# A change to a kernel

A Trainium2 kernel in raw Bass. Each change is traced through the code before it is run; then its result is given, and at the end why.

## The inputs

From the reference program:

~~~python
kernel_name = 'mk_gnn_preln_d1_gnn_r8_d8cb73'
_drawn_inputs = setup_inputs
def setup_inputs(seed: int=0):
    np.random.seed(seed)
    _w = jnp.asarray
    def _rec_inputs():
        import jax
        import jax.numpy as jnp
        _gk = jax.random.key(seed)
        x = -0.0001006 + 1 * jax.random.normal(jax.random.fold_in(_gk, 1), (12500, 48), jnp.float32)
        src = jax.random.randint(jax.random.fold_in(_gk, 2), (400000,), 0, 12500, jnp.int32)
        dst = jnp.minimum((12500 * jax.random.uniform(jax.random.fold_in(_gk, 3), (400000,)) ** 2.0).astype(jnp.int32), 99999)
        _o = jnp.argsort(dst, stable=True)
        src = src[_o]
        dst = dst[_o]
        edge_attr_32 = 0.000189758 + 1.00013 * jax.random.normal(jax.random.fold_in(_gk, 11), (400000, 32), jnp.float32)
        return (x, src, dst, edge_attr_32)
    x, src, dst, edge_attr_32 = _rec_inputs()
    def _L0_gnn_setup():
        import jax, jax.numpy as jnp
        import numpy as np
        N_NODES = 12500
        key = jax.random.key(seed)
        k1, k2, k3, k4, k5, k6 = jax.random.split(key, 6)
        node_dim, edge_dim, hidden = (48, 32, 128)
        E = 200000
        x = jax.random.normal(k1, (N_NODES, node_dim), dtype=jnp.float32)
        edge_index = jax.random.randint(k2, (2, E), 0, N_NODES, dtype=jnp.int64)
        edge_attr = jax.random.normal(k3, (E, edge_dim), dtype=jnp.float32)
        in_dim = 2 * node_dim + edge_dim
        s1 = 1.0 / np.sqrt(in_dim)
        s2 = 1.0 / np.sqrt(hidden)
        W1 = jax.random.uniform(k4, (in_dim, hidden), minval=-s1, maxval=s1, dtype=jnp.float32)
        b1 = jax.random.uniform(k5, (hidden,), minval=-s1, maxval=s1, dtype=jnp.float32)
        W2 = jax.random.uniform(k6, (hidden, node_dim), minval=-s2, maxval=s2, dtype=jnp.float32)
        b2 = jnp.zeros((node_dim,), dtype=jnp.float32)
        return {'x': x, 'edge_index': edge_index, 'edge_attr': edge_attr, 'W1': W1, 'b1': b1, 'W2': W2, 'b2': b2}
    _L0_gnn_all = _L0_gnn_setup()
    _L0_gnn_in = {k: v for k, v in _L0_gnn_all.items() if k in ('W1', 'b1', 'W2', 'b2')}
    del _L0_gnn_all
    return {'x': x, 'src': src, 'dst': dst, 'edge_attr_32': edge_attr_32, 'L0_gnn_W1': _L0_gnn_in['W1'], 'L0_gnn_b1': _L0_gnn_in['b1'], 'L0_gnn_W2': _L0_gnn_in['W2'], 'L0_gnn_b2': _L0_gnn_in['b2']}
def setup_inputs(seed=0):
    import zlib
    import numpy as np
    out = dict(_drawn_inputs(seed))
    spreads = {'L0_gnn_b2': (0.0, 0.1)}
    factors = {}
    for name, (base, spread) in spreads.items():
        noise = np.random.default_rng([zlib.crc32(name.encode()), seed]).standard_normal(out[name].shape)
        drawn = base * np.exp(spread * noise) if base else spread * noise
        out[name] = jnp.asarray(drawn.astype(out[name].dtype))
    for name, factor in factors.items():
        out[name] = (out[name] * factor).astype(out[name].dtype)
    return out
~~~

## The kernel

This version passes the check below. Parts that the changes do not touch are left out, as marked.

~~~python
from contextlib import ExitStack
import concourse.bass as bass
from concourse import mybir
F32 = mybir.dt.float32
I32 = mybir.dt.int32
F32R = mybir.dt.float32r
ALU = mybir.AluOpType
ACT = mybir.ActivationFunctionType
AX = mybir.AxisListType
ds = bass.ds
P = 128
BANK = 512
TILES = 4
SLOTS = 4
WIN = 48
EPS = 1e-5
PAD_NODE = 64
PERIOD = 16
BLOCKS = 9
RUN_PARTS = (6, 5)
RUN_BLOCKS = (5, 4)
PARTS = sum(RUN_PARTS)
LOW_BITS = 12
SPLIT_BITS = 6
WORD_SHIFT = 12
FIELD_SHIFT = 24
FIELD_MARK = 1 << FIELD_SHIFT + SPLIT_BITS - 1
HT_SLOTS = 4
EARLY = 16
EARLY_A = 32
EARLY_B = 8
EARLY_C = 24
FOLD = 4
LEAD = 4
STEP_TILES = (3, 3)
ROUND = len(STEP_TILES)
ROUND_TILES = sum(STEP_TILES)
LEAD_TILES = LEAD // ROUND * ROUND_TILES
GATHER_TILES = PERIOD // ROUND * ROUND_TILES
CYCLE_TILES = GATHER_TILES + TILES
CYCLES = 58
EXTRA = 14
EXTRA_TILES = EXTRA // ROUND * ROUND_TILES
PAD_TILES = 5
COUNT_PIECES = PERIOD
ALL_TILES = EARLY * TILES + LEAD_TILES + CYCLES * CYCLE_TILES - TILES + EXTRA_TILES
def gnn(nc, x_rows, x_main, x_last, x_t, src_t, src_p, dst_t, dst_n, edge_t, w1, b1, w2, b2, out_t):
    feat, n_nodes = x_t.shape
    edge_feat, edge_cols = edge_t.shape
    hidden = w1.shape[1]
    n_tiles = edge_cols // P
    e_cols = TILES * P
    cycles = CYCLES
    groups = EARLY + LEAD + cycles * (PERIOD + 1) - 1 + EXTRA
    true_tiles = n_tiles - PAD_TILES
    n_edges = true_tiles * P
    items = cycles - 1
    fetched = LEAD + cycles * PERIOD + EXTRA
    early_tiles = EARLY * TILES
    p_cols = items * e_cols // P
    span = BLOCKS * P
    whole = feat * 2 // 3
    words = feat + whole
    runs = TILES * len(RUN_PARTS)
    full = n_nodes // P
    last = n_nodes - full * P
    node_tiles = full + 1
    padded = node_tiles * P
    chunk_tiles, units = 14, 7
    chunks = node_tiles // chunk_tiles
    e_row = 64
    k_rows = e_row + edge_feat
    h_rows = 2 * feat + 1
    late = 16
    late_groups = late + 2
    front = n_nodes * 95 // 100
    pieces = 5
    front_piece = front // pieces
    gen_cols, gen_k = 500, 5
    rounds = n_nodes // (gen_cols * gen_k)
    assert hidden == P and 0 < last < P and feat == WIN and k_rows <= P
    assert chunks * chunk_tiles == node_tiles and chunk_tiles == 2 * units
    assert n_tiles == ALL_TILES and cycles > EARLY + 5
    assert BLOCKS * PARTS >= node_tiles and RUN_PARTS[0] * words <= BANK and 2 * runs == PERIOD
    assert sum(RUN_BLOCKS) == BLOCKS
    assert PERIOD == 4 * SLOTS and LEAD == SLOTS and early_tiles == EARLY_A + EARLY_B + EARLY_C
    assert rounds * gen_cols * gen_k == n_nodes and front_piece * pieces == front
    a_table = nc.dram_tensor("a_table", [padded, hidden], F32).ap()
    b_table = nc.dram_tensor("b_table", [padded, hidden], F32).ap()
    dst_row = nc.dram_tensor("dst_row", [P, n_tiles], F32).ap()
    key_row = nc.dram_tensor("key_row", [P, p_cols], F32).ap()
    base_row = nc.dram_tensor("base_row", [1, groups], F32).ap()
    ctx = ExitStack()
    with ctx:
        def sb(name, shape, dt=F32):
            return ctx.enter_context(nc.sbuf_tensor(name, shape, dt))
        def sem(name):
            return ctx.enter_context(nc.semaphore(name))
        nodes = sb("nodes", [P, padded])
        src_sb = sb("src_sb", [P, n_tiles], I32)
        dst_sb = sb("dst_sb", [P, n_tiles], I32)
        dst_rel = sb("dst_rel", [P, n_tiles])
        gath = sb("gath", [P, SLOTS, TILES, hidden])
        lhs = sb("lhs", [k_rows, SLOTS, e_cols])
# ... lines 105 to 109 left out
        sums_p = sb("sums_p", [P, WIN])
        idx = sb("idx", [P, SLOTS, TILES], I32)
        work = sb("work", [P, node_tiles * feat])
        h_tab = sb("h_tab", [P, BLOCKS * PARTS, words], F32R)
# ... lines 114 to 152 left out
        win_at = 2 * half_stage
        slot_cols = [STEP_TILES[u % ROUND] * P for u in range(SLOTS)]
        slot_at = [win_at + sum(slot_cols[0:u]) for u in range(SLOTS)]
        dst_bc = [nodes[e_row:e_row + WIN, slot_at[u]:slot_at[u] + slot_cols[u]] for u in range(SLOTS)]
# ... lines 157 to 171 left out
        early_parts = ((early_b, 0, EARLY_B), (early_a[:, 0:16, :], EARLY_B, 16), (early_a[:, 16:32, :], EARLY_B + 16, 16),
                       (early_c[:, 0:12, :], EARLY_B + EARLY_A, 12), (early_c[:, 12:24, :], EARLY_B + EARLY_A + 12, 12))
        held = EARLY_B + EARLY_A + 12
        p_dst_bc = nodes[e_row:e_row + WIN, 0:e_cols]
        dst_nat = dst_rel[:]
        gen_oh = h_tab[:].rearrange("p q f -> p (q f)")[:, 0:gen_k * gen_cols].rearrange("p (k c) -> p k c", k=gen_k)
        x_sb = work[:].rearrange("p (j f) -> p j f", f=feat)
        x_sb_i = x_sb.bitcast(I32)
        at = 0
        def part(cols):
            nonlocal at
            at += cols
            assert at <= node_tiles * feat
            return work[:, at - cols:at]
        p_hot = p_hot_sb[:, 0:2 * BLOCKS * P].rearrange("p (b i e) -> p b i e", b=2, i=BLOCKS)
        p_key = part(e_cols)
        assert e_cols <= chunk_tiles * feat
        p_sel = part(2 * PARTS * words).rearrange("p (b w j) -> p b w j", b=2, j=PARTS)
        p_words = part(TILES * words).rearrange("p (t w) -> p t w", t=TILES)
        p_words_i = p_words.bitcast(I32)
        p_low = part(TILES * whole).rearrange("p (t w) -> p t w", t=TILES).bitcast(I32)
        p_bits = part(TILES * whole).rearrange("p (t w) -> p t w", t=TILES).bitcast(I32)
        p_h_i = p_h[:].bitcast(I32)
        p_above = part((PARTS + 1) * TILES).rearrange("p (j t) -> p j t", t=TILES)
        p_mask = part(PARTS * TILES).rearrange("p (j t) -> p j t", t=TILES)
        p_lhs = part(e_cols)
        p_r = part(e_cols).rearrange("p (t h) -> p t h", t=TILES)
        p_onehot = part(TILES * WIN).rearrange("p (t w) -> p t w", t=TILES)
        inside = sq_sb[:].rearrange("p t f -> p (t f)").rearrange("p (b c) -> p b c", b=2)
        gen_z = gath[:, 0, 0, :]
        gen_b = gath[:, 1, 0, :]
        gen_a = gath[:, 2, 0, :]
        gen_zt = gath[:, 3, 0, :]
        ps = ctx.enter_context(nc.psum_tensor("ps", [P, 8, BANK], F32))
        ps_ab = ps[:, 0:4, :].rearrange("p s (j w) -> p s j w", j=2)
        ps_ht = ps[0:2 * feat, 4:6, 0:2 * P]
        ps_z = ps[:, 0:2, :]
        ps_sum = ps[:, 2, 0:FOLD * WIN]
        ps_out = ps[:, 3, 0:FOLD * WIN]
        ps_end = ps[:, 5, 0:FOLD * WIN]
        ps_sum_p = ps[:, 2, FOLD * WIN:(FOLD + 1) * WIN]
        ps_out_p = ps[0:feat, 3, FOLD * WIN:(FOLD + 1) * WIN]
        ps_cov = ps[0:1, 4, 0:1]
        ps_run = ps[:, 4:6, 0:RUN_PARTS[0] * words]
        ps_p = ps[:, 6, :]
        iota_ps = ps[:, 7, 0:WIN]
        key_iota_ps = ps[:, 7, WIN:WIN + BLOCKS]
        stores = ((0, 3), (3, 7))
        store_of = [k for k, (u0, u1) in enumerate(stores) for _ in range(u0, u1)]
        x_first, x_second, x_rest = sem("x_first"), sem("x_second"), sem("x_rest")
        x_tail, xt_in, pads_zero = sem("x_tail"), sem("xt_in"), sem("pads_zero")
        w_in, we_in, w2_in = sem("w_in"), sem("we_in"), sem("w2_in")
        dst_in, dst_nat_in, src_in = sem("dst_in"), sem("dst_nat_in"), sem("src_in")
        dst_float, dst_row_stored = sem("dst_float"), sem("dst_row_stored")
        tail_zero, ident_zero, ident_ready = sem("tail_zero"), sem("ident_zero"), sem("ident_ready")
        ones_ready, iota_ready, iota_copied = sem("ones_ready"), sem("iota_ready"), sem("iota_copied")
        base_step, base_ready, base_stored, base_spread = sem("base_step"), sem("base_ready"), sem("base_stored"), sem("base_spread")
        rel_ready, wide_ready = sem("rel_ready"), sem("wide_ready")
        first_ready, inside_step = sem("first_ready"), sem("inside_step")
        cov_summed, flag_ready = sem("cov_summed"), sem("flag_ready")
        settled_step, settled_ready = sem("settled_step"), sem("settled_ready")
        stat_step, var_ready, std_ready, rstd_ready = sem("stat_step"), sem("var_ready"), sem("std_ready"), sem("rstd_ready")
        h_ready, h_turned, ht_ready = sem("h_ready"), sem("h_turned"), sem("ht_ready")
        prod_ready, ab_ready = sem("prod_ready"), sem("ab_ready")
        b_stored = [[sem(f"b_stored{k}_{b}") for b in range(2)] for k in range(len(stores))]
        a_stored = [[sem(f"a_stored{k}_{b}") for b in range(2)] for k in range(len(stores))]
        idx_ready, hot_ready, hott_ready = sem("idx_ready"), sem("hot_ready"), sem("hott_ready")
        gathered = [sem(f"gathered{u}") for u in range(SLOTS)]
        loaded = [sem(f"loaded{u}") for u in range(SLOTS)]
        dst_loaded = [sem(f"dst_loaded{u}") for u in range(SLOTS)]
        z_lead, z_added, r_ready = sem("z_lead"), sem("z_added"), sem("r_ready")
        summed, sums_copied, b2_ready = sem("summed"), sem("sums_copied"), sem("b2_ready")
        end_folded, out_added = sem("end_folded"), sem("out_added")
        out_stored = sem("out_stored")
        g_idx_in, g_e_in, g_gathered = sem("g_idx_in"), sem("g_e_in"), sem("g_gathered")
        g_z, g_step, g_r, g_turned, g_rt = sem("g_z"), sem("g_step"), sem("g_r"), sem("g_turned"), sem("g_rt")
        g_prod, g_msg, g_hot, g_sum, g_acc = sem("g_prod"), sem("g_msg"), sem("g_hot"), sem("g_sum"), sem("g_acc")
        key_step, key_stored = sem("key_step"), sem("key_stored")
        hi_ready, lo_ready, wide_zero, w_hi_ready, w_lo_ready = sem("hi_ready"), sem("lo_ready"), sem("wide_zero"), sem("w_hi_ready"), sem("w_lo_ready")
        p_key_in, p_loaded, p_dst_in = sem("p_key_in"), sem("p_loaded"), sem("p_dst_in")
        p_hot_ready, p_above_ready, p_mask_ready = sem("p_hot_ready"), sem("p_above_ready"), sem("p_mask_ready")
        p_picked, p_h_ready, p_lhs_ready = sem("p_picked"), sem("p_h_ready"), sem("p_lhs_ready")
        p_dst_hot, p_dst_hot_t, p_r_ready = sem("p_dst_hot"), sem("p_dst_hot_t"), sem("p_r_ready")
        p_b2_ready, p_copied = sem("p_b2_ready"), sem("p_copied")
        p_out_added = sem("p_out_added")
        early_in, early_step, early_var = sem("early_in"), sem("early_step"), sem("early_var")
        early_rows = [sem(f"early_rows{q}") for q in range(5)]
        early_std, early_rstd, early_ready = sem("early_std"), sem("early_rstd"), sem("early_ready")
        early_kept = sem("early_kept")
        pack_step, packed, words_kept = sem("pack_step"), sem("packed"), sem("words_kept")
        ident_copied = sem("ident_copied")
        unpack_step, p_unpacked = sem("unpack_step"), sem("p_unpacked")
        waited = sem("waited")
        a_rows = a_table.rearrange("(j p) h -> p j h", p=P)
        b_rows = b_table.rearrange("(j p) h -> p j h", p=P)
        dst_flat = dst_row.rearrange("p t -> (p t)").unsqueeze(0)
        key_flat = key_row.rearrange("p t -> (p t)").unsqueeze(0)
        def group_of(k, it):
            if k < LEAD:
                return EARLY + k
            k -= LEAD
            c = min(k // PERIOD, cycles - 1)
            return EARLY + LEAD + c * (PERIOD + 1) + k - c * PERIOD + it * (PERIOD + 1)
        def step_tiles(k):
            return STEP_TILES[k % ROUND]
        def within(k):
            return k // ROUND * ROUND_TILES + sum(STEP_TILES[0:k % ROUND])
        def tile_of(k, it):
            if k < LEAD:
                return early_tiles + within(k)
            k -= LEAD
            c = min(k // PERIOD, cycles - 1)
            return early_tiles + LEAD_TILES + c * CYCLE_TILES + within(k - c * PERIOD) + it * CYCLE_TILES
        def p_tile(c, it):
            return early_tiles + LEAD_TILES + GATHER_TILES + (c + it) * CYCLE_TILES
        kinds = 2 + 3 * ROUND
        def by_kind(rows):
            a, b = early_tiles, early_tiles + LEAD_TILES
            c = b + (cycles - 1) * CYCLE_TILES
            early = rows[:, 0:a].rearrange("p (g t) -> p g t", t=TILES)
            lead = rows[:, a:b].rearrange("p (j t) -> p j t", t=ROUND_TILES)
            whole = rows[:, b:c].rearrange("p (c t) -> p c t", t=CYCLE_TILES)
            steps = whole[:, :, 0:GATHER_TILES].rearrange("p c (j t) -> p c j t", t=ROUND_TILES)
            last = rows[:, c:c + GATHER_TILES + EXTRA_TILES].rearrange("p (j t) -> p j t", t=ROUND_TILES)
            ends = [(sum(STEP_TILES[0:h]), sum(STEP_TILES[0:h + 1])) for h in range(ROUND)]
            return ([early, whole[:, :, GATHER_TILES:]] + [lead[:, :, t0:t1] for t0, t1 in ends]
                    + [steps[:, :, :, t0:t1] for t0, t1 in ends] + [last[:, :, t0:t1] for t0, t1 in ends])
        def bases_by_kind(row):
            a, b = EARLY, EARLY + LEAD
            c = b + (cycles - 1) * (PERIOD + 1)
            lead = row[:, a:b].rearrange("p (j h) -> p j h", h=ROUND)
            whole = row[:, b:c].rearrange("p (c g) -> p c g", g=PERIOD + 1)
            steps = whole[:, :, 0:PERIOD].rearrange("p c (j h) -> p c j h", h=ROUND)
            last = row[:, c:groups].rearrange("p (j h) -> p j h", h=ROUND)
            return ([row[:, 0:a], whole[:, :, PERIOD]] + [lead[:, :, h] for h in range(ROUND)]
                    + [steps[:, :, :, h] for h in range(ROUND)] + [last[:, :, h] for h in range(ROUND)])
        def fills(k, it):
            return k // SLOTS + 1 + PERIOD // SLOTS * it
        def p_group(c, it):
            return EARLY + LEAD + PERIOD + (c + it) * (PERIOD + 1)
        def place_p(c, it):
            return 2 * c + 1 + 2 * it if c < EARLY else c + EARLY + it
        def place_e(c, it):
            return 2 * c + 2 * it
        def step_summed(c, j, it):
            return (c + it) * PERIOD + j + LEAD - 2
        def z_summed(k, it):
            return it * PERIOD + k - 1
        def fold_summed(k, it):
            return it * PERIOD + k // FOLD * FOLD + FOLD + 1
        block = ctx.enter_context(nc.Block())
        @block.sync
        def _(sp):
# ... lines 325 to 346 left out
            def load_edges(k, it, first):
                u = k % SLOTS
                if not first and k < SLOTS + 3:
                    sp.wait_ge(z_lead, k - SLOTS + 1)
                elif not first:
                    sp.wait_ge(summed, z_summed(k - SLOTS, it))
                cols = step_tiles(k) * P
                sp.dma_start(dst_bc[u], dst_flat[:, ds(tile_of(k, it) * P, cols)].partition_broadcast(WIN)
                             ).then_inc(dst_loaded[u], 16)
                sp.dma_start(lhs[e_row:k_rows, u, 0:cols], edge_t[:, ds(tile_of(k, it) * P, cols)]).then_inc(loaded[u], 16)
            def load_key(c, it, first=False):
                n = c + it
                if not first:
                    sp.wait_ge(p_hot_ready, TILES * n)
                sp.dma_start(p_key, key_flat[:, ds(n * e_cols, e_cols)].partition_broadcast(P)).then_inc(p_key_in, 16)
# ... lines 362 to 389 left out
            def load_a(k, it):
                g, u = group_of(k, it), k % SLOTS
                base = sp.value_load(base_i[0:1, ds(g, 1)], min_val=0, max_val=n_nodes - WIN)
                sp.dma_start(rhs[0:WIN, u, :], a_table[ds(base, WIN), :]).then_inc(loaded[u], 16)
# ... lines 394 to 404 left out
            def load_tail(g, tile, z_before):
                if z_before is not None:
                    sp.wait_ge(summed, z_before)
                sp.dma_start(p_dst_bc, dst_flat[:, ds(tile * P, e_cols)].partition_broadcast(WIN)).then_inc(p_dst_in, 16)
                sp.dma_start(p_lhs[feat:e_row, :], edge_t[0:edge_feat // 2, ds(tile * P, e_cols)]).then_inc(p_loaded, 16)
                sp.dma_start(p_lhs[e_row + WIN:P, :], edge_t[edge_feat // 2:edge_feat, ds(tile * P, e_cols)]
                             ).then_inc(p_loaded, 16)
                base = sp.value_load(base_i[0:1, ds(g, 1)], min_val=0, max_val=n_nodes - WIN)
                sp.dma_start(rhs_p[e_row:e_row + WIN, :], a_table[ds(base, WIN), :]).then_inc(p_loaded, 16)
# ... lines 414 to 435 left out
                sp.dma_start(out_sb[:, b * half_stage:(b + 1) * half_stage], x_t[:, b * half_stage:(b + 1) * half_stage]
                             ).then_inc(xt_in, 16)
            sp.wait_ge(words_kept, chunks)
            cycle(0, 0, first=True)
            cycle(1, 0)
            with sp.Fori(0, EARLY - 2) as it:
                cycle(2, it)
            cycle(EARLY, 0)
            cycle(EARLY + 1, 0)
            with sp.Fori(0, cycles - 4 - EARLY) as it:
                cycle(EARLY + 2, it)
            cycle(cycles - 2, 0, more=False)
            cycle(cycles - 1, 0, final=True, more=False)
            sp.wait_ge(flag_ready, 1)
            outside = sp.value_load(flag[0:1, 0:1], min_val=0, max_val=n_edges)
            with sp.If(outside > 0):
                sp.wait_ge(out_added, fetched)
                sp.wait_ge(p_out_added, items + EARLY)
                def load_tile(t):
                    sp.dma_start(gen_idx[:, 0:1], src_t[:, ds(t, 1)], allow_slow_non_contiguous=True).then_inc(g_idx_in, 16)
                    sp.dma_start(gen_idx[:, 1:2], dst_t[:, ds(t, 1)], allow_slow_non_contiguous=True).then_inc(g_idx_in, 16)
                    sp.dma_start(lhs[e_row:k_rows, 1, 0:P], edge_t[:, ds(t * P, P)]).then_inc(g_e_in, 16)
                load_tile(0)
                with sp.Fori(1, true_tiles) as t:
                    sp.wait_ge(g_acc, t * rounds)
                    sp.sem_inc(waited)
                    load_tile(t)
                sp.wait_ge(g_acc, true_tiles * rounds)
            with sp.Else():
                sp.wait_ge(out_added, fetched)
                sp.wait_ge(p_out_added, items + EARLY)
            sp.dma_start(out_t[:, front:n_nodes], out_sb[:, front:n_nodes]).then_inc(out_stored, 16)
            front_settled = sp.value_load(settled[0:1, 0:1], min_val=0, max_val=1)
            with sp.If(front_settled < 1):
                for k in range(pieces):
                    part = slice(k * front_piece, (k + 1) * front_piece)
                    sp.dma_start(out_t[:, part], out_sb[:, part]).then_inc(out_stored, 16)
            with sp.Else():
                sp.nop()
            sp.wait_ge(out_stored, 16 * (pieces + 1))
        @block.gpsimd
        def _(pool):
            nc.gpsimd.memset(x_sb[:, full, :], 0.0).then_inc(tail_zero, 1)
            nc.gpsimd.memset(ident[:], 0.0).then_inc(ident_zero, 1)
            pool.wait_ge(ident_zero, 1)
            nc.gpsimd.affine_select(out=ident[:], in_=ident[:], compare_op=ALU.not_equal, fill=1.0, base=0,
                                    pattern=[[-1, P]], channel_multiplier=1).then_inc(ident_ready, 1)
            nc.gpsimd.memset(ones_col[:], 1.0).then_inc(ones_ready, 1)
            nc.gpsimd.iota(iota_gen[:, 0:WIN], [[1, WIN]], base=0, channel_multiplier=0,
                           allow_small_or_imprecise_dtypes=True).then_inc(iota_ready, 1)
            nc.gpsimd.iota(iota_part[:], [[0, 1]], base=0, channel_multiplier=1,
                           allow_small_or_imprecise_dtypes=True).then_inc(iota_ready, 1)
            nc.gpsimd.iota(key_iota[:], [[P, BLOCKS]], base=0, channel_multiplier=1,
                           allow_small_or_imprecise_dtypes=True).then_inc(iota_ready, 1)
            nc.gpsimd.iota(part_from[:], [[span, PARTS + 1]], base=0, channel_multiplier=0,
                           allow_small_or_imprecise_dtypes=True).then_inc(iota_ready, 1)
            pool.wait_ge(early_in, 16)
            for q, (rows, first, count) in enumerate(early_parts):
                for t in range(count):
                    pool.indirect_dma_start(rows[:, t, :], None, x_rows, bass.IndirectOffsetOnAxis(
                        ap=src_sb[:, first + t:first + t + 1], axis=0)).then_inc(early_rows[q], 16)
            for k in range(len(stores)):
                pool.wait_ge(b_stored[k][0], 16 * ((chunks + 1) // 2))
                pool.wait_ge(b_stored[k][1], 16 * (chunks // 2))
            def gather_group(k, it):
                s, u = it * PERIOD + k, k % SLOTS
                pool.wait_ge(idx_ready, s + 1)
                pool.sem_inc(waited)
                for t in range(step_tiles(k)):
                    pool.indirect_dma_start(
                        gath[:, u, t, :], None, b_table,
                        bass.IndirectOffsetOnAxis(ap=idx[:, u, t:t + 1], axis=0)).then_inc(gathered[u], 16)
            for k in range(LEAD):
                if k == SLOTS - 1:
                    pool.wait_ge(early_ready, 1)
                gather_group(k, 0)
            with pool.Fori(0, cycles) as it:
                for k in range(LEAD, LEAD + PERIOD):
                    gather_group(k, it)
            for k in range(fetched - EXTRA, fetched):
                gather_group(k, 0)
            nc.gpsimd.iota(iota_gen[:, WIN:gen_cols], [[1, gen_cols - WIN]], base=WIN, channel_multiplier=0,
                           allow_small_or_imprecise_dtypes=True).then_inc(iota_ready, 1)
            nc.gpsimd.iota(gen_off[:], [[gen_cols, gen_k]], base=0, channel_multiplier=0,
                           allow_small_or_imprecise_dtypes=True).then_inc(iota_ready, 1)
            pool.wait_ge(flag_ready, 1)
            outside = pool.value_load(flag[0:1, 0:1], min_val=0, max_val=n_edges)
            with pool.If(outside > 0):
                pool.wait_ge(summed, fetched)
                with pool.Fori(0, true_tiles) as t:
                    pool.wait_ge(g_idx_in, 32 * (t + 1))
                    pool.sem_inc(waited)
                    pool.indirect_dma_start(gen_b, None, b_table, bass.IndirectOffsetOnAxis(
                        ap=gen_idx[:, 0:1], axis=0)).then_inc(g_gathered, 16)
                    pool.indirect_dma_start(gen_a, None, a_table, bass.IndirectOffsetOnAxis(
                        ap=gen_idx[:, 1:2], axis=0)).then_inc(g_gathered, 16)
            with pool.Else():
                pool.nop()
        @block.scalar
        def _(act):
            def root(c):
                act.wait_ge(var_ready, c + 1)
                nc.scalar.activation(stat[:, 3, :], stat[:, 2, :], ACT.Sqrt).then_inc(std_ready, 1)
            def keep_hi(c):
                act.wait_ge(h_ready, c + 1)
                if c >= 2:
                    act.wait_ge(h_turned, (c - 1) * units)
                nc.scalar.copy(h_pair[:, c % 2, :, 0:feat], x_sb[:, c * chunk_tiles:(c + 1) * chunk_tiles, :]).then_inc(hi_ready, 1)
            def keep_words(c):
                part = slice(c * chunk_tiles, (c + 1) * chunk_tiles)
                act.wait_ge(packed, c + 1)
                nc.scalar.copy(h_tab[:, part, 0:feat], x_sb[:, part, :])
                nc.scalar.copy(h_tab[:, part, feat:words], pack_low[c % 2].rearrange("p (j w) -> p j w", w=whole)
                               ).then_inc(words_kept, 1)
            def take_ht(n):
                act.wait_ge(h_turned, n + 1)
                if n >= HT_SLOTS:
                    act.wait_ge(prod_ready, n - HT_SLOTS + 1)
                nc.scalar.copy(h_t[0:2 * feat, n % HT_SLOTS, :], ps_ht[:, n % 2, :]).then_inc(ht_ready, 1)
            def take_ab(c, u):
                act.wait_ge(prod_ready, c * units + u + 1)
                if c >= 2:
                    act.wait_ge(b_stored[store_of[u]][c % 2], 16 * (c // 2))
                    act.wait_ge(a_stored[store_of[u]][c % 2], 16 * (c // 2))
                nc.scalar.copy(ab_stage[:, c % 2, 2 * u:2 * u + 2, :, :].rearrange("p j t h -> p j (t h)"),
                               ps_ab[:, (c * units + u) % 4, :, :]).then_inc(ab_ready, 1)
            act.dma_start(src_sb[:, 0:early_tiles], src_t[:, 0:early_tiles]).then_inc(early_in, 16)
            act.wait_ge(ident_ready, 1)
            nc.scalar.copy(ident_r[:], ident[:]).then_inc(ident_copied, 1)
            root(0)
            act.wait_ge(w_in, 80)
            nc.scalar.copy(w_ab[:, 0, :, :], w_raw[:]).then_inc(w_hi_ready, 1)
            keep_hi(0)
            take_ht(0)
            for c in range(chunks):
                for u in range(units):
                    if u == 1 and c + 1 < chunks:
                        root(c + 1)
                    if u == 3 and c + 1 < chunks:
# ... lines 575 to 580 left out
                    if c == chunks - 1 and u == 0:
                        act.wait_ge(src_in, 32)
                        for s in range(SLOTS):
                            nc.scalar.copy(idx[:, s, 0:step_tiles(s)], src_sb[:, ds(tile_of(s, 0), step_tiles(s))]
                                           ).then_inc(idx_ready, 1)
            act.wait_ge(iota_ready, 4)
# ... lines 587 to 596 left out
            def take_idx(k, it):
                s, u, n = it * PERIOD + k, k % SLOTS, step_tiles(k)
                act.wait_ge(summed, s - SLOTS + 1)
                nc.scalar.copy(idx[:, u, 0:n], src_sb[:, ds(tile_of(k, it), n)]).then_inc(idx_ready, 1)
            def weigh_b2(k, it):
                s, u = it * PERIOD + k, k % SLOTS
                act.wait_ge(hott_ready, s + 1)
                if k >= 2 * FOLD:
                    act.wait_ge(summed, fold_summed(k - 2 * FOLD, it))
                act.sem_inc(waited)
                c0 = k % FOLD * WIN
                nc.scalar.activation(deg_diag[0:WIN, k // FOLD % 2, c0:c0 + WIN], ident[0:WIN, 0:WIN], ACT.Copy,
                                     scale=deg[:, u:u + 1]).then_inc(b2_ready, 1)
            def rectify(k, it):
                s, u = it * PERIOD + k, k % SLOTS
                act.wait_ge(z_added, s + 1)
                z = gath[:, u, 0:step_tiles(k), :]
                nc.scalar.activation(z, z, ACT.Relu).then_inc(r_ready, 1)
            def copy_sums(k, it, n=FOLD):
                act.wait_ge(summed, it * PERIOD + k + 1)
                nc.scalar.copy(sums[:, 0:n * WIN], ps_sum[:, 0:n * WIN]).then_inc(sums_copied, 1)
            def copy_sums_tail(k, it):
                act.wait_ge(summed, it * PERIOD + k + 1)
                nc.scalar.copy(sums_p[:], ps_sum_p).then_inc(p_copied, 1)
            def pick(r, c, it):
# ... lines 622 to 624 left out
                if q == 0 and (t >= 2 or c):
                    act.wait_ge(p_h_ready, n * TILES + t - 1)
                act.sem_inc(waited)
                for j in range(RUN_PARTS[q]):
                    at_j = RUN_PARTS[0] * q + j
# ... lines 630 to 632 left out
            def keep_tail_h(place, turned):
                act.wait_ge(p_dst_hot_t, place + 1)
                act.wait_ge(summed, turned)
                nc.scalar.copy(p_lhs[0:feat, :], ps_p[0:feat, :]).then_inc(p_lhs_ready, 1)
            def keep_early(c, it):
                if c:
                    act.wait_ge(summed, step_summed(c - 1, PERIOD - 1, it))
                else:
                    act.wait_ge(early_ready, 3)
                nc.scalar.copy(early_now[:], early_h[:, ds(it * TILES + c * TILES, TILES), :]).then_inc(early_kept, 1)
            def rectify_tail(z_made):
                act.wait_ge(summed, z_made)
                nc.scalar.activation(p_b2_deg[e_row:e_row + WIN, :], b2_bc[e_row:e_row + WIN, :], ACT.Copy,
                                     scale=p_deg[e_row:e_row + WIN, :]).then_inc(p_b2_ready, 1)
                nc.scalar.activation(p_r, ps_p.rearrange("p (t h) -> p t h", t=TILES), ACT.Relu).then_inc(p_r_ready, 1)
# ... lines 648 to 716 left out
        def _(dve):
# ... lines 718 to 740 left out
            def write_h(c):
                dve.wait_ge(rstd_ready, c + 1)
                nc.vector.scalar_tensor_tensor(
                    x_sb[:, c * chunk_tiles:(c + 1) * chunk_tiles, :], x_sb[:, c * chunk_tiles:(c + 1) * chunk_tiles, :], 0.0,
                    stat[:, 4, :].unsqueeze(2).to_broadcast([P, chunk_tiles, feat]),
                    ALU.max, ALU.mult).then_inc(h_ready, 1)
            def split_lo(c):
                dve.wait_ge(hi_ready, c + 1)
                nc.vector.tensor_tensor(h_pair[:, c % 2, :, feat:2 * feat], x_sb[:, c * chunk_tiles:(c + 1) * chunk_tiles, :],
                                        h_pair[:, c % 2, :, 0:feat].bitcast(F32), ALU.subtract).then_inc(lo_ready, 1)
# ... lines 751 to 801 left out
            def set_pair():
                nc.vector.memset(rhs[0:e_row, :, :], 0.0).then_inc(ones_ready, 1)
                nc.vector.memset(deg_diag[:], 0.0).then_inc(wide_ready, 1)
                nc.vector.memset(w2_wide[:, feat:P], 0.0).then_inc(wide_ready, 1)
                nc.vector.memset(b2_wide[:, feat:P], 0.0).then_inc(wide_ready, 1)
                nc.vector.memset(h_tab[:, node_tiles:BLOCKS * PARTS, :].bitcast(F32), 0.0).then_inc(wide_zero, 1)
# ... lines 808 to 811 left out
            def find_bases():
                dve.wait_ge(dst_in, 16)
                for tiles, bases in zip(by_kind(dst_sb[0:1, :]), bases_by_kind(base_f[:])):
                    nc.vector.tensor_scalar(bases, tiles[..., 0], float(n_nodes - WIN), None, ALU.min).then_inc(base_step, 1)
                dve.wait_ge(base_step, kinds)
                nc.vector.tensor_copy(base_i[:], base_f[:]).then_inc(base_ready, 1)
            def float_dst():
                dve.wait_ge(dst_nat_in, 16)
                nc.vector.tensor_copy(dst_nat, dst_nat.bitcast(I32)).then_inc(dst_float, 1)
# ... lines 821 to 831 left out
            def find_rel():
                dve.wait_ge(base_spread, 16)
                dve.wait_ge(iota_ready, 4)
                nc.vector.tensor_scalar(first_node[:], base_bc[0:WIN, :], iota_part[0:WIN, :], None, ALU.add
                                        ).then_inc(first_ready, 1)
                dve.wait_ge(dst_row_stored, 16)
                for rel, tiles, bases in zip(by_kind(dst_rel[:]), by_kind(dst_sb[:]), bases_by_kind(base_bc)):
                    nc.vector.tensor_tensor(rel, tiles, bases.unsqueeze(len(tiles.shape) - 1).to_broadcast(tiles.shape),
                                            ALU.subtract).then_inc(rel_ready, 1)
            def count_inside(q):
                a, b = q * n_tiles // COUNT_PIECES, (q + 1) * n_tiles // COUNT_PIECES
                rel, inner = dst_rel[:, a:b], inside[:, q % 2, 0:b - a]
                nc.vector.tensor_scalar(inner, rel, 0.0, None, ALU.is_ge).then_inc(inside_step, 1)
                dve.wait_ge(inside_step, 2 * q + 1)
                nc.vector.scalar_tensor_tensor(inner, rel, float(WIN), inner, ALU.is_lt, ALU.mult,
                                               accum_out=counted[:, q:q + 1]).then_inc(inside_step, 1)
            def sum_inside():
                dve.wait_ge(inside_step, 2 * COUNT_PIECES)
                nc.vector.tensor_reduce(covered[:], counted[:], AX.X, ALU.add).then_inc(inside_step, 1)
                nc.vector.tensor_reduce(late_min[:, 0:1], base_f[:, groups - late_groups:groups], AX.X, ALU.min
                                        ).then_inc(settled_step, 1)
                dve.wait_ge(settled_step, 1)
                nc.vector.tensor_scalar(late_min[:, 1:2], late_min[:, 0:1], float(front), None, ALU.is_ge
                                        ).then_inc(settled_step, 1)
            def set_flags():
                dve.wait_ge(cov_summed, 1)
                nc.vector.tensor_scalar(flag[:], ps_cov, -1.0, float(n_edges), ALU.mult, ALU.add
                                        ).then_inc(flag_ready, 1)
                dve.wait_ge(settled_step, 2)
                dve.wait_ge(flag_ready, 1)
                nc.vector.scalar_tensor_tensor(settled[:], flag[:], 0.0, late_min[:, 1:2], ALU.is_equal, ALU.mult
                                               ).then_inc(settled_ready, 1)
            def float_and_split():
                float_dst()
                split_keys()
            def pack_and_early():
                pack_words(0)
                early_stats(0)
            asides = {2: find_bases, 3: float_and_split, 4: pack_and_early, 5: lambda: pack_words(1), 6: lambda: pack_words(2)}
            for c in range(2, chunks):
                stats(c, c - 1, asides.get(c))
                write_h(c)
            split_lo(chunks - 1)
            find_rel()
            def write_early():
                dve.wait_ge(early_std, 1)
                nc.vector.reciprocal(early_stat[:, 4, 0:held], early_stat[:, 3, 0:held]).then_inc(early_rstd, 1)
                dve.wait_ge(early_rstd, 1)
                dve.wait_ge(rel_ready, kinds)
                for rows, first, count in ((early_b, 0, EARLY_B), (early_a, EARLY_B, EARLY_A),
                                           (early_c[:, 0:12, :], EARLY_B + EARLY_A, 12)):
                    part = slice(first, first + count)
                    nc.vector.scalar_tensor_tensor(early_h[:, part, :], rows, 0.0,
                                                   early_stat[:, 4, part].unsqueeze(2).to_broadcast([P, count, feat]),
                                                   ALU.max, ALU.mult).then_inc(early_ready, 1)
            def write_last_early():
                rows, first, count = early_parts[4]
                part = slice(first, first + count)
                dve.wait_ge(early_std, 2)
                nc.vector.reciprocal(early_stat[:, 4, part], early_stat[:, 3, part]).then_inc(early_rstd, 1)
                dve.wait_ge(early_rstd, 2)
                nc.vector.scalar_tensor_tensor(early_h[:, part, :], rows, 0.0,
                                               early_stat[:, 4, part].unsqueeze(2).to_broadcast([P, count, feat]),
                                               ALU.max, ALU.mult).then_inc(early_ready, 1)
            def make_hot(k, it):
                s, u, n = it * PERIOD + k, k % SLOTS, step_tiles(k)
                if k >= SLOTS:
                    dve.wait_ge(summed, s - SLOTS + 1)
                nc.vector.tensor_tensor(
                    onehot[:, u, 0:n, :], iota_ps.unsqueeze(1).to_broadcast([P, n, WIN]),
                    dst_rel[:, ds(tile_of(k, it), n)].unsqueeze(2).to_broadcast([P, n, WIN]),
                    ALU.is_equal).then_inc(hot_ready, 1)
            def make_hot_t(k, it):
                s, g, u = it * PERIOD + k, group_of(k, it), k % SLOTS
                dve.wait_ge(dst_loaded[u], 16 * fills(k, it))
                dve.wait_ge(loaded[u], 32 * fills(k, it))
                if k >= SLOTS:
                    dve.wait_ge(b2_ready, s - SLOTS + 1)
                cols = step_tiles(k) * P
                nc.vector.tensor_scalar(lhs[0:WIN, u, 0:cols], dst_bc[u], first_node[:, ds(g, 1)], None,
                                        ALU.is_equal, ALU.add, accum_out=deg[:, u:u + 1]).then_inc(hott_ready, 1)
            def add_z(k, it):
                s, u = it * PERIOD + k, k % SLOTS
                if k < 3:
                    dve.wait_ge(z_lead, k + 1)
                else:
                    dve.wait_ge(summed, z_summed(k, it))
                n = step_tiles(k)
                dve.wait_ge(gathered[u], 16 * n * fills(k, it))
                z = gath[:, u, 0:n, :].rearrange("p t h -> p (t h)")
                nc.vector.tensor_tensor(z, ps_z[:, k % 2, 0:n * P], z, ALU.add).then_inc(z_added, 1)
            def add_out(k, it, after_p=None):
                bases = [dve.value_load(base_i[0:1, ds(group_of(k - 1 + h, it), 1)], min_val=0, max_val=n_nodes - WIN)
                         for h in range(2)]
                if k == fetched - 1:
                    dve.wait_ge(end_folded, 1)
                else:
                    dve.wait_ge(summed, fold_summed(k, it))
                if after_p is not None:
                    dve.wait_ge(p_out_added, after_p + 1)
                for h in range(2):
                    if k > 1 or h:
                        dve.wait_ge(out_added, it * PERIOD + k - 1 + h)
                    c0 = (k - 1 + h) % FOLD * WIN
                    at_out = ps_end if k // FOLD == (fetched - 1) // FOLD else ps_out
                    nc.vector.tensor_tensor(out_sb[:, ds(bases[h], WIN)], at_out[0:feat, c0:c0 + WIN],
                                            out_sb[:, ds(bases[h], WIN)], ALU.add).then_inc(out_added, 1)
            def key_hot(t, c, it):
                n = c + it
                if t == 0:
                    dve.wait_ge(p_key_in, 16 * (n + 1))
                if t >= 2 or c:
                    dve.wait_ge(summed, step_summed(c, 4 * t - 4, it))
                else:
                    dve.wait_ge(h_turned, chunks * units)
                nc.vector.tensor_tensor(
                    p_hot[:, t % 2, :, :], p_key[:, t * P:(t + 1) * P].unsqueeze(1).to_broadcast([P, BLOCKS, P]),
                    key_iota_ps.unsqueeze(2).to_broadcast([P, BLOCKS, P]), ALU.is_equal).then_inc(p_hot_ready, 1)
            def part_masks(c, it):
                n = c + it
                if c:
                    dve.wait_ge(p_mask_ready, n)
                nc.vector.tensor_tensor(
                    p_above, src_sb[:, ds(p_tile(c, it), TILES)].unsqueeze(1).to_broadcast([P, PARTS + 1, TILES]),
                    part_from[:].unsqueeze(2).to_broadcast([P, PARTS + 1, TILES]), ALU.is_ge).then_inc(p_above_ready, 1)
                dve.wait_ge(p_above_ready, n + 1)
                if c:
                    dve.wait_ge(p_picked, n * runs)
                nc.vector.tensor_tensor(p_mask, p_above[:, 0:PARTS, :], p_above[:, 1:PARTS + 1, :], ALU.subtract
                                        ).then_inc(p_mask_ready, 1)
            def sum_picked(t, c, it):
                n = c + it
                dve.wait_ge(p_picked, n * runs + 2 * (t + 1))
                if t == 0 and c:
                    dve.wait_ge(p_unpacked, 2 * n)
                nc.vector.tensor_reduce(p_words[:, t, :], p_sel[:, t % 2, :, :], AX.X, ALU.add
                                        ).then_inc(p_h_ready, 1)
            def unpack_words(c, it):
                n = c + it
                done = 3 * n
                shared, m = p_words_i[:, :, feat:words], feat - whole
                dve.wait_ge(p_h_ready, TILES * (n + 1))
                if c:
                    dve.wait_ge(summed, step_summed(c, 5, it))
                    dve.wait_ge(p_unpacked, 2 * n)
                nc.vector.tensor_scalar(p_low, shared, WORD_SHIFT, (1 << LOW_BITS) - 1, ALU.logical_shift_right,
                                        ALU.bitwise_and).then_inc(unpack_step, 1)
                nc.vector.tensor_scalar(p_bits, shared, FIELD_MARK, (1 << SPLIT_BITS) - 1 << FIELD_SHIFT, ALU.bitwise_xor,
                                        ALU.bitwise_and).then_inc(unpack_step, 1)
                dve.wait_ge(unpack_step, done + 1)
                nc.vector.tensor_tensor(p_h_i[:, :, 0:whole], p_words_i[:, :, 0:whole], p_low, ALU.bitwise_or
                                        ).then_inc(p_unpacked, 1)
                dve.wait_ge(unpack_step, done + 2)
                nc.vector.scalar_tensor_tensor(p_h_i[:, :, whole:feat], p_bits[:, :, 0:m], FIELD_SHIFT,
                                               p_words_i[:, :, whole:feat], ALU.logical_shift_right, ALU.bitwise_or
                                               ).then_inc(unpack_step, 1)
# ... lines 988 to 991 left out
            def dst_hot_tail(tile, sums_before):
                if sums_before is not None:
                    dve.wait_ge(summed, sums_before)
                nc.vector.tensor_tensor(
                    p_onehot, iota_ps.unsqueeze(1).to_broadcast([P, TILES, WIN]),
                    dst_rel[:, ds(tile, TILES)].unsqueeze(2).to_broadcast([P, TILES, WIN]),
                    ALU.is_equal).then_inc(p_dst_hot, 1)
            def dst_hot_t_tail(g, place, z_before):
                dve.wait_ge(p_dst_in, 16 * (place + 1))
                dve.wait_ge(p_loaded, 48 * (place + 1))
                if z_before is not None:
                    dve.wait_ge(summed, z_before)
                    dve.wait_ge(p_b2_ready, place)
                nc.vector.tensor_scalar(p_lhs[e_row:e_row + WIN, :], p_dst_bc, first_node[:, ds(g, 1)], None,
                                        ALU.is_equal, ALU.add, accum_out=p_deg[e_row:e_row + WIN, :]
                                        ).then_inc(p_dst_hot_t, 1)
            def add_out_tail(g, folded, it, k):
                base = dve.value_load(base_i[0:1, ds(g, 1)], min_val=0, max_val=n_nodes - WIN)
                dve.wait_ge(summed, folded)
                dve.wait_ge(out_added, it * PERIOD + k + 1)
                nc.vector.tensor_tensor(out_sb[:, ds(base, WIN)], ps_out_p, out_sb[:, ds(base, WIN)], ALU.add
                                        ).then_inc(p_out_added, 1)
# ... lines 1014 to 1103 left out
            with dve.If(outside > 0):
                dve.wait_ge(iota_ready, 6)
                with dve.Fori(0, true_tiles) as t:
# ... lines 1107 to 1127 left out
                    dve.wait_ge(g_step, 6 * t + 6)
                    dve.sem_inc(waited)
                    with dve.Fori(0, rounds) as r:
                        k = t * rounds + r
# ... lines 1132 to 1144 left out
        def _(pe):
            def turn_h(n):
                if n % units == 0:
                    pe.wait_ge(lo_ready, n // units + 1)
                if n >= 2:
                    pe.wait_ge(ht_ready, n - 1)
                for j in range(2):
                    mm = nc.tensor.matmul(ps_ht[:, n % 2, j * P:(j + 1) * P],
                                          h_pair[:, n // units % 2, 2 * (n % units) + j, :], ident_r[:],
                                          start=True, stop=True)
                mm.then_inc(h_turned, 1)
            def products(n):
                pe.wait_ge(ht_ready, n + 1)
                if n >= 4:
                    pe.wait_ge(ab_ready, n - 3)
                for j in range(2):
                    for w in range(2):
                        mm = nc.tensor.matmul(ps_ab[:, n % 4, j, :],
                                              h_t[:, n % HT_SLOTS, j * P:(j + 1) * P],
                                              w_ab[:, w, :, :].rearrange("p t h -> p (t h)"), start=(w == 0), stop=(w == 1))
                mm.then_inc(prod_ready, 1)
# ... lines 1166 to 1178 left out
            def make_z(k, it):
                s, u = it * PERIOD + k, k % SLOTS
                pe.wait_ge(hott_ready, s + 1)
                if k >= 2:
                    pe.wait_ge(z_added, s - 1)
                for t in range(step_tiles(k)):
                    mm = nc.tensor.matmul(ps_z[:, k % 2, t * P:(t + 1) * P], lhs[:, u, t * P:(t + 1) * P],
                                          rhs[:, u, :], start=True, stop=True)
                if k < 3:
                    mm.then_inc(z_lead, 1)
            def make_sums(k, it):
                s, u = it * PERIOD + k, k % SLOTS
                pe.wait_ge(r_ready, s + 1)
                for t in range(step_tiles(k)):
                    mm = nc.tensor.matmul(ps_sum[:, k % FOLD * WIN:(k % FOLD + 1) * WIN], gath[:, u, t, :], onehot[:, u, t, :],
                                          start=(t == 0), stop=(t == step_tiles(k) - 1))
                mm.then_inc(summed, 1)
            def fold(k, it, n=FOLD):
                to = ps_end if k == fetched - 1 else ps_out
                pe.wait_ge(sums_copied, it * (PERIOD // FOLD) + k // FOLD + 1)
                nc.tensor.matmul(to[:, 0:n * WIN], w2_wide[:], sums[:, 0:n * WIN], start=True, stop=False)
                mm = nc.tensor.matmul(to[:, 0:n * WIN], b2_wide[:], deg_diag[:, k // FOLD % 2, 0:n * WIN],
                                      start=False, stop=True)
                if k == fetched - 1:
                    mm.then_inc(end_folded, 1)
# ... lines 1204 to 1213 left out
            def turn_p(c, it):
                pe.wait_ge(p_unpacked, 2 * (c + it + 1))
                pe.sem_inc(waited)
                for t in range(TILES):
                    nc.tensor.transpose(ps_p[0:feat, t * P:(t + 1) * P], p_h[:, t, :], ident[:])
            def turn_e(c, it):
                pe.wait_ge(early_kept, c + it + 1)
                pe.sem_inc(waited)
                for t in range(TILES):
                    nc.tensor.transpose(ps_p[0:feat, t * P:(t + 1) * P], early_now[:, t, :], ident[:])
            def make_z_tail(place):
                pe.wait_ge(p_lhs_ready, place + 1)
                for t in range(TILES):
                    nc.tensor.matmul(ps_p[:, t * P:(t + 1) * P], p_lhs[:, t * P:(t + 1) * P], rhs_p[:],
                                     start=True, stop=True)
            def make_sums_tail(place):
                pe.wait_ge(p_r_ready, place + 1)
                pe.wait_ge(p_dst_hot, place + 1)
                for t in range(TILES):
                    nc.tensor.matmul(ps_sum_p, p_r[:, t, :], p_onehot[:, t, :], start=(t == 0), stop=(t == TILES - 1))
            def fold_tail(place):
                pe.wait_ge(p_copied, place + 1)
                pe.wait_ge(p_b2_ready, place + 1)
                nc.tensor.matmul(ps_out_p, w2_sb, sums_p[:], start=True, stop=False)
                nc.tensor.matmul(ps_out_p, p_b2_deg[e_row:e_row + WIN, :], ident[e_row:e_row + WIN, e_row:e_row + WIN],
                                 start=False, stop=True)
            def count_all():
                pe.wait_ge(inside_step, 2 * COUNT_PIECES + 1)
                pe.wait_ge(p_picked, items * runs)
                nc.tensor.matmul(ps_cov, covered[:], ones_col[:], start=True, stop=True).then_inc(cov_summed, 1)
# ... lines 1244 to 1298 left out
            with pe.If(outside > 0):
                pe.wait_ge(out_added, fetched)
                pe.wait_ge(p_out_added, items + EARLY)
                with pe.Fori(0, true_tiles) as t:
                    pe.wait_ge(g_e_in, 16 * (t + 1))
                    pe.sem_inc(waited)
                    nc.tensor.matmul(ps[:, 0, 0:hidden], lhs[e_row:k_rows, 1, 0:P], rhs[e_row:k_rows, 0, :],
                                     start=True, stop=True).then_inc(g_z, 1)
# ... lines 1307 to 1310 left out
                    pe.wait_ge(g_msg, t + 1)
                    pe.sem_inc(waited)
                    with pe.Fori(0, rounds) as r:
                        pe.wait_ge(g_hot, t * rounds + r + 1)
# ... lines 1315 to 1320 left out
_INS = ["x_rows", "x_main", "x_last", "x_t", "src_t", "src_p", "dst_t", "dst_n", "edge_t", "w1", "b1", "w2", "b2"]
# ... lines 1322 to 1336 left out
def kernel(x, src, dst, edge_attr_32, L0_gnn_W1, L0_gnn_b1, L0_gnn_W2, L0_gnn_b2):
# ... lines 1338 to 1343 left out
    for name, a in zip(_INS, given):
        arrays[f"in_{name}"] = a
        args.append(nc.dram_tensor(f"in_{name}", a.shape, mybir.dt.from_np(a.dtype), kind="ExternalInput").ap())
    out = nc.dram_tensor("out_t", given[3].shape, F32, kind="ExternalOutput").ap()
# ... lines 1348 to 1351 left out
~~~

## The check

Each version is built for the chip and then run in the instruction-level simulator with its race detector on. The run must end, and the outputs must be finite and agree with the reference within bounds. A version can fail by a data race, a semaphore race, a deadlock, NaN or inf, wrong values, a read of memory that it has not written, or a refusal by the build. The simulator fills memory that was never written with NaN and refuses most reads of bytes that still belong to an earlier tile. The race detector takes semaphore waits and drains, with what follows from them, as order. Queue order serves between TensorE's matmuls and transposes, except in the row-tile case below; on another engine it does not order a compute instruction's write after an earlier compute instruction's read, whatever the distance. It also counts as data races, when nothing orders them, two engines on one PSUM bank and 32-partition quadrant, reads included; two matmuls from different row tiles of one tiling mode into one bank and quadrant; and two Pool instructions in which different Q7 cores both read or both write the same 16 partitions, the cores being counted from each operand's start partition. A wait on an engine's compute instruction covers its earlier compute instructions. Most reads of SBUF or PSUM bytes last written under another tensor's name are refused, padding included.

## Change 1, to the kernel above

~~~diff
--- before.py
+++ after.py
@@ -34,6 +34,7 @@
 LEAD = 4
 STEP_TILES = (3, 3)
 ROUND = len(STEP_TILES)
+IN_FLIGHT = 2
 ROUND_TILES = sum(STEP_TILES)
 LEAD_TILES = LEAD // ROUND * ROUND_TILES
 GATHER_TILES = PERIOD // ROUND * ROUND_TILES
@@ -236,7 +237,7 @@
         b_stored = [[sem(f"b_stored{k}_{b}") for b in range(2)] for k in range(len(stores))]
         a_stored = [[sem(f"a_stored{k}_{b}") for b in range(2)] for k in range(len(stores))]
         idx_ready, hot_ready, hott_ready = sem("idx_ready"), sem("hot_ready"), sem("hott_ready")
-        gathered = [sem(f"gathered{u}") for u in range(SLOTS)]
+        gathered = [[sem(f"gathered{u}_{t}") for t in range(STEP_TILES[u % ROUND])] for u in range(SLOTS)]
         loaded = [sem(f"loaded{u}") for u in range(SLOTS)]
         dst_loaded = [sem(f"dst_loaded{u}") for u in range(SLOTS)]
         z_lead, z_added, r_ready = sem("z_lead"), sem("z_added"), sem("r_ready")
@@ -500,11 +501,15 @@
             def gather_group(k, it):
                 s, u = it * PERIOD + k, k % SLOTS
                 pool.wait_ge(idx_ready, s + 1)
-                pool.sem_inc(waited)
                 for t in range(step_tiles(k)):
+                    if t >= IN_FLIGHT:
+                        pool.wait_ge(gathered[u][t - IN_FLIGHT], 16 * fills(k, it))
+                    elif k:
+                        pool.wait_ge(gathered[(k - 1) % SLOTS][t - IN_FLIGHT + step_tiles(k - 1)], 16 * fills(k - 1, it))
+                    pool.sem_inc(waited)
                     pool.indirect_dma_start(
                         gath[:, u, t, :], None, b_table,
-                        bass.IndirectOffsetOnAxis(ap=idx[:, u, t:t + 1], axis=0)).then_inc(gathered[u], 16)
+                        bass.IndirectOffsetOnAxis(ap=idx[:, u, t:t + 1], axis=0)).then_inc(gathered[u][t], 16)
             for k in range(LEAD):
                 if k == SLOTS - 1:
                     pool.wait_ge(early_ready, 1)
@@ -917,7 +922,8 @@
                 else:
                     dve.wait_ge(summed, z_summed(k, it))
                 n = step_tiles(k)
-                dve.wait_ge(gathered[u], 16 * n * fills(k, it))
+                for t in range(n):
+                    dve.wait_ge(gathered[u][t], 16 * fills(k, it))
                 z = gath[:, u, 0:n, :].rearrange("p t h -> p (t h)")
                 nc.vector.tensor_tensor(z, ps_z[:, k % 2, 0:n * P], z, ALU.add).then_inc(z_added, 1)
             def add_out(k, it, after_p=None):
~~~

### Trace

1. The hunks in order.
   - Hunk 1 adds the constant `IN_FLIGHT = 2`.
   - Hunk 2 turns `gathered` from four semaphores into a list of lists, one per slot and tile.
   - Hunk 3 rewrites `gather_group` on the Pool queue: new waits on `gathered`, `pool.sem_inc(waited)` moved into the tile loop, and each gather increments `gathered[u][t]`.
   - Hunk 4 changes the wait in `add_z` on the Vector queue. No SBUF buffer, PSUM bank, shape or tensor index moves.

2. Sizes of the new list. `STEP_TILES = (3, 3)` and `ROUND = 2`, so `STEP_TILES[u % ROUND]` is 3 for u = 0..3, giving 12 semaphores. `step_tiles(k)` is `STEP_TILES[k % ROUND]`, and SLOTS = 4 is a multiple of ROUND, so `k % SLOTS` and `k` give the same length. Every `gathered[u][t]` with t in 0..2 exists.
   Is the semaphore budget exceeded? The printed `sem(...)` lines from `x_first` to `waited` create 127 with four `gathered`; the change makes 135. The Trainium skill's overview page gives 256 per NeuronCore. What the builder reserves is not shown, but 121 remain.

3. Indices of the new waits. For t = 2 the line is `pool.wait_ge(gathered[u][t - IN_FLIGHT], ...)`, index 0. For t = 0 and 1 with k > 0 it is `gathered[(k - 1) % SLOTS][t - IN_FLIGHT + step_tiles(k - 1)]`, indices 1 and 2. For k = 0, t = 0 and 1, `elif k` is false and nothing is waited for. No index is negative or beyond 2.

4. First trips by hand, `fills(k, it) = k // 4 + 1 + 4 * it`.
   - k = 0: tiles 0 and 1 issue freely; tile 2 waits `gathered[0][0] >= 16`, already issued.
   - k = 1: tile 0 waits `gathered[0][1] >= 16`, tile 1 waits `gathered[0][2] >= 16`, tile 2 waits `gathered[1][0] >= 16`.
   - k = 2 and 3 follow alike.
   Each wait names the gather issued two places earlier, so no wait names a gather still ahead on the same queue.

5. The loop boundary. Does k = 4 inside `pool.Fori(0, cycles)` name the right fill of the group before it? At it = 0 the group before is k = 3, whose fill is 1; `fills(3, 0) = 1`. At it = 1 the group before is k = 19 of trip 0: slot 3, `fills(19, 0) = 4 + 1 = 5`. The code asks for `fills(3, 1) = 0 + 1 + 4 = 5` on `(4 - 1) % 4 = 3`. Equal, so the threshold is 80 with exactly five fills issued.
   Middle trip it = 30, k = 11: u = 3, group before k = 10 in slot 2, `fills(10, 30) = 2 + 1 + 120 = 123`, threshold 1968; the gather just issued there was that fill.

6. The tail loop. `fetched = 4 + 58 * 16 + 14 = 946`, so the range begins at 932. The last loop group is k = 19, it = 57: `fills(19, 57) = 4 + 1 + 228 = 233`. The tail's first wait uses `fills(931, 0) = 232 + 1 = 233` on slot 3. Equal. The last group, k = 945, is slot 1 with `fills = 237`, threshold 3792, well below the 11376 that the old single semaphore reached. No cycle and no missed count.

7. Can a Pool wait hang because a gather needs something later on Pool? A gather once issued needs its offsets in `idx` and its destination slot, both settled by `pool.wait_ge(idx_ready, s + 1)` before the group, the slot of group 3 by the `early_ready` wait as well. The early gathers increment `early_rows`, not `gathered`. The `early_ready` wait at k = 3 stands before `gather_group(3, 0)` as it did, and the new waits of groups 0 to 2 name only gathers of groups 0 to 2. The Vector, Scalar and TensorE queues wait on Pool only through the gathers, which need no later Pool instruction.

8. Is one semaphore shared by two gathers in flight? Fill f + 1 of `gathered[u][t]` is issued only after `idx_ready` for s, which `take_idx` raises after `act.wait_ge(summed, s - SLOTS + 1)`. That sum follows `r_ready`, which follows `z_added`, and `add_z` of s - 4 waits all three `gathered[u][t]` at fill f. So at most one fill is outstanding per semaphore. The DMA page's warning that only the full 16 per transfer means the data landed is met: every threshold is a multiple of 16 and nothing else can fill the count.

9. `add_z`. Before, one wait for `16 * n * fills` = 48 per fill covered three gathers. Now three waits, each `16 * fills(k, it)`, for t = 0, 1, 2. For k = 0: 16, 16, 16. For s = 945: 3792 each. The read and write of `gath[:, u, 0:n, :]` therefore follow every gathered tile. The three waits stand directly before the `tensor_tensor`, with no branch between.

10. Does anything else still use `gathered` as a flat list? The printed uses are the definition, `gather_group` and `add_z`, all changed; the fallback path uses `g_gathered`. The partly left out functions listed as `cycle`, `run_p`, `make_z` and others cannot be seen in full, and are not guessed at.

11. Reuse hazards. Pool's gather overwrites slot u after the TensorE read in `make_sums` of s - 4, through `summed` and `idx_ready`; the wait precedes t = 0 and so all tiles. `idx[:, u, t]` is rewritten by `take_idx` only after the same sum, later than gather completion by step 8. Moving `sem_inc(waited)` into the loop keeps the idx wait ahead of the first gather.

12. `waited` now gets three increments per group from Pool, 2838 in the gather groups. No printed line waits on it, so neither a count nor an order hangs on it. Other engines add to it too, which matters only to a waiter.

13. Register expressions. `16 * fills(k - 1, it)` is an integer plus a multiple of the loop variable, the same kind as the `add_z` threshold on the Vector queue. No new operand reaches an engine datapath, and the indirect DMA stays on Pool with the same access patterns.

14. Weighing. The change limits gathers in flight to two and splits the completion counts; it only adds order. The riskiest new access is the cross-group wait at the loop edge (k = 4, it > 0); step 5 closes it with `fills(3, it)` equal to `fills(19, it - 1)`. The remaining doubt is unseen use of `gathered` and builder limits. The forecast is that the check passes.

Verdict before the run: it passes the check (chance of passing: 92 in 100).

### Result

The version passed the check. It also gave the right result on a Trainium2 chip.

## Why change 1 passed

A near version failed with a semaphore race:

~~~text
SemaphoreRace: Pool (I-3733) waits for semaphore $152 gathered0 >= 16, which can be met by Pool (I-3727) (incremented it to 16) and also by Pool (I-3731) (incremented it to 32): on hardware the wait may pass after either.
~~~

From that version to this one:

~~~diff
--- before.py
+++ after.py
@@ -238,5 +238,5 @@
         a_stored = [[sem(f"a_stored{k}_{b}") for b in range(2)] for k in range(len(stores))]
         idx_ready, hot_ready, hott_ready = sem("idx_ready"), sem("hot_ready"), sem("hott_ready")
-        gathered = [sem(f"gathered{u}") for u in range(SLOTS)]
+        gathered = [[sem(f"gathered{u}_{t}") for t in range(STEP_TILES[u % ROUND])] for u in range(SLOTS)]
         loaded = [sem(f"loaded{u}") for u in range(SLOTS)]
         dst_loaded = [sem(f"dst_loaded{u}") for u in range(SLOTS)]
@@ -504,12 +504,11 @@
                 for t in range(step_tiles(k)):
                     if t >= IN_FLIGHT:
-                        pool.wait_ge(gathered[u], 16 * (step_tiles(k) * (fills(k, it) - 1) + t - IN_FLIGHT + 1))
+                        pool.wait_ge(gathered[u][t - IN_FLIGHT], 16 * fills(k, it))
                     elif k:
-                        n = step_tiles(k - 1)
-                        pool.wait_ge(gathered[(k - 1) % SLOTS], 16 * (n * fills(k - 1, it) + t - IN_FLIGHT + 1))
+                        pool.wait_ge(gathered[(k - 1) % SLOTS][t - IN_FLIGHT + step_tiles(k - 1)], 16 * fills(k - 1, it))
                     pool.sem_inc(waited)
                     pool.indirect_dma_start(
                         gath[:, u, t, :], None, b_table,
-                        bass.IndirectOffsetOnAxis(ap=idx[:, u, t:t + 1], axis=0)).then_inc(gathered[u], 16)
+                        bass.IndirectOffsetOnAxis(ap=idx[:, u, t:t + 1], axis=0)).then_inc(gathered[u][t], 16)
             for k in range(LEAD):
                 if k == SLOTS - 1:
@@ -924,5 +923,6 @@
                     dve.wait_ge(summed, z_summed(k, it))
                 n = step_tiles(k)
-                dve.wait_ge(gathered[u], 16 * n * fills(k, it))
+                for t in range(n):
+                    dve.wait_ge(gathered[u][t], 16 * fills(k, it))
                 z = gath[:, u, 0:n, :].rearrange("p t h -> p (t h)")
                 nc.vector.tensor_tensor(z, ps_z[:, k % 2, 0:n * P], z, ALU.add).then_inc(z_added, 1)
~~~

The easiest break was a Pool wait for one gather on a semaphore that another gather in flight also raises. `.then_inc(gathered[u][t], 16)` gives each slot and tile its own semaphore, so `gathered[u][t - IN_FLIGHT]` at `16 * fills(k, it)` can be met by one gather only. The next fill of that semaphore is issued after `idx_ready`, which follows `summed` of four groups before, and so `add_z`'s wait for all three tiles.

The near version kept one `gathered[u]` and waited for partial counts. At k = 0, t = 2 its threshold is 16 * (3 * 0 + 2 - 2 + 1) = 16, which is the message's `gathered0 >= 16`. I-3727 and I-3731 are likely the gathers of tiles 0 and 1, both unwaited at that point. The message states the rule: a wait that either increment can meet is a semaphore race. The Trainium skill's DMA page gives the chip side: two transfers in flight on one semaphore can fill the count before the first has landed.

The kernel before the change shared `gathered[u]` too, but its printed wait was `16 * n * fills(k, it)`, 48 per fill, which needs all three gathers. In the passing version the three `add_z` waits cover the same gathers.

The trace in hindsight. The forecast was right. Step 8 decided it: it asked whether one semaphore serves two gathers in flight and closed that through `idx_ready`, `summed` and `add_z`. Steps 5 and 6 recount correctly: thresholds 80 and 1968, and fill 233 at both ends of the tail boundary. Step 2's 127, 135 and 121 recount too.

Step 7 is false in "wait on Pool only through the gathers". Scalar also waits on `ident_ready` and Vector on `iota_ready`, both raised by Pool compute instructions. The first four `iota_ready` increments precede the gathers and the last two follow them, for the fallback, so its verdict stands.

Step 10 is false in naming `make_z` among the partly left out functions: it is printed in full, and no printed line names `run_p`. That step left uses of `gathered` in left-out lines open; the pass settles that nothing there breaks the build or the run. It also settles the builder-limit doubt of step 14.

To carry over. When a wait for a whole group of DMAs on one semaphore is replaced by waits for single members, check that no two members in flight raise the same semaphore, and that the next fill of each is issued only after the earlier one was waited for.
